# Three-layer edge-conditioned graph convolution with batch norm and max aggregation

A Trainium2 kernel in raw Bass, and a series of changes to it. Each change is traced through the code, then its result is given.

Edges lie in 128 partition streams, cut into 124 chunks of 26 columns that alternate between two slots. In each chunk Pool gathers the first `TG` columns from a table in HBM into `G[s]`, while PE looks up the other `TP` columns with one-hot matmuls into four `pG` banks, from which Vector's `pick` takes a maximum into `xe[s]`. In the convolution passes PE transposes `xe` and multiplies it by `edge_w`, and ACT copies the results into the remaining columns of `G[s]`. Vector then multiplies by the edge attributes, reduces, and runs a segmented scan whose rows SP stores. Hand-written semaphores order the engines: `s_idx` and `got` for gathers, `s_gath` and `s_pick` for the `pG` banks, `s_xt`, `s_xeT`, `s_prod` and `s_rowsG` for the product, and `s_pace`, which Pool raises between gathers and PE waits for.

## The inputs

The reference program's inputs, by name, type and shape:

~~~text
x: float32 [12500, 16]
src: int32 [412500]
dst: int32 [412500]
edge_attr_8: float32 [412500, 8]
edge_weight1: float32 [412500, 1]
L0_gnn_edge_w: float32 [3, 8, 256]
L0_gnn_edge_b: float32 [3, 256]
L0_gnn_root_w: float32 [3, 16, 16]
L0_gnn_root_b: float32 [3, 16]
L0_gnn_bn_gamma: float32 [2, 16]
L0_gnn_bn_beta: float32 [2, 16]
L0_gnn_pred_w: float32 [16, 16]
L0_gnn_pred_b: float32 [16]
L1_gnn_W: float32 [16, 16]
L1_gnn_b: float32 [16]
~~~

## The kernel

This version passes the check below. Parts that the changes do not touch are left out, as marked.

~~~python
import numpy as np
import concourse.bass as bass
from concourse import mybir
from contextlib import ExitStack
F32, BF16, F16, I32 = mybir.dt.float32, mybir.dt.bfloat16, mybir.dt.float16, mybir.dt.int32
F32R = mybir.dt.float32r
ALU = mybir.AluOpType
ACT = mybir.ActivationFunctionType
AX = mybir.AxisListType
P = 128
N, D, EF, E, LAYERS = 12500, 16, 8, 412500, 3
FB = EF + 1
ROW = FB * D
NB = -(-N // P)
NPAD = NB * P
LAST = N - (NB - 1) * P
T = 26
CHUNKS = 124
STREAM = T * CHUNKS
EPAD = P * STREAM
SLOTS = 2
GB = 7
GROUPS = NB // GB
CW = ROW + D
PER_BANK = 512 // CW
TP = 8
TH = 5
HALVES = ((0, TH), (TH, TP))
TG = T - TP
ZONES = 4
NEAR = 25
BANKS = 4
HEAD = 4
W0, W1, W2 = 104, 64, 62
PE_EDGES = TP * P
FAR = 2.0 ** 90
BIG = 1.5e38
LN_EPS = BN_EPS = 1e-5
assert EPAD >= E and E > (P - 1) * STREAM and GROUPS * GB == NB and GROUPS % SLOTS == 0
assert CHUNKS % SLOTS == 0 and CHUNKS <= P and ZONES * NEAR >= NB and TH * D <= P
assert W0 * W1 * W2 == EPAD and STREAM % W2 == 0
class Count:
    def __init__(self, sem):
        self.sem, self.n = sem, 0
def build(nc, io):
    ctx = ExitStack()
    def sb(name, shape, dt=F32):
        return ctx.enter_context(nc.sbuf_tensor(name, shape, dt))
    def sem(name):
        return Count(ctx.enter_context(nc.semaphore(name)))
    def slots(make, name, *a):
        return [make(f"{name}{s}", *a) for s in range(SLOTS)]
    with ctx:
        conv_table = nc.dram_tensor("conv_table", (NPAD, ROW), F32, kind="Internal").ap()
        max_table = nc.dram_tensor("max_table", (NPAD, D), F32, kind="Internal").ap()
        scanned = nc.dram_tensor("scanned", (EPAD, D), F32, kind="Internal").ap()
        key_rows = nc.dram_tensor("key_rows", (CHUNKS, PE_EDGES), F16, kind="Internal").ap()
        near_rows = nc.dram_tensor("near_rows", (CHUNKS, PE_EDGES), F16, kind="Internal").ap()
# ... lines 59 to 98 left out
        G = slots(sb, "gathered", [P, T, ROW])
# ... lines 100 to 112 left out
        dst = G[1][:, :, :].rearrange("p t c -> p (t c)")[:, 0:STREAM].bitcast(I32)
        pe_src, pe_tmp = (t[0:CHUNKS, :, :].rearrange("p b d -> p (b d)")[:, 0:PE_EDGES].bitcast(I32)
                          for t in (agg, tmp))
        hs = slots(sb, "hs", [P, GB * D + 1])
        hT = slots(sb, "hT", [GB * D + 1, P])
        rows = slots(sb, "rows", [P, GB, ROW])
        pT = [ctx.enter_context(nc.psum_tensor(f"pT{s}", [P, 512], F32)) for s in range(SLOTS)]
        pY = [ctx.enter_context(nc.psum_tensor(f"pY{s}", [P, 3, 512], F32)) for s in range(SLOTS)]
# ... lines 121 to 126 left out
        s_free = slots(sem, "s_free")
        s_idx = slots(sem, "s_idx")
        s_run = slots(sem, "s_run")
        s_runfree = slots(sem, "s_runfree")
        s_step = sem("s_step")
        s_found = sem("s_found")
        s_hs = slots(sem, "s_hs")
        s_tr = slots(sem, "s_tr")
        s_hT = slots(sem, "s_hT")
        s_mm = slots(sem, "s_mm")
        s_rows = slots(sem, "s_rows")
        s_rowsfree = slots(sem, "s_rowsfree")
        s_keys = sem("s_keys")
        s_hotk = slots(sem, "s_hotk")
        s_gath = sem("s_gath")
        s_pick = sem("s_pick")
        s_xt = sem("s_xt")
        s_xeT = sem("s_xeT")
        s_prod = sem("s_prod")
        s_rowsG = sem("s_rowsG")
        s_abs = sem("s_abs")
        s_pace = sem("s_pace")
        s_v = sem("s_v")
        s_p = sem("s_p")
        s_a = sem("s_a")
        s_tab = sem("s_tab")
        s_out = sem("s_out")
        tick = {e: sem(f"s_tick_{e}") for e in ("pool", "act", "dve", "pe", "sp")}
        programs = {e: [] for e in ("sync", "gpsimd", "scalar", "vector", "tensor")}
        def on(engine):
            return programs[engine].append
        def gate(eng, who, s, value):
            eng.wait_ge(s.sem, value)
            if who in ("pool", "act", "sp"):
                eng.sem_inc(tick[who].sem, 1)
        def bump(s, n=1):
            s.n += n
            return s.n
        first_loads = [(node_id, io["node_id"]), (row_first, io["row_first"]), (dst, io["dst"]), (x, io["x"]),
                       (ident, io["ident"]), (conv_w, io["conv_w"][0])]
        loads = [(pe_src, io["pe_src"]), (src, io["src"]), (lanes, io["lanes"]),
                 (real, io["real"]), (lin_w, io["lin_w"]), (gamma, io["gamma"]), (beta, io["beta"]),
                 (edge_i, io["borders"]), (zone_lane, io["zone_lane"]), (near_mask, io["near_mask"]),
                 (row_i, io["borders_row"]), (edge_w, io["edge_w"][0])]
        def sync_start(e):
            for lot, s in ((first_loads, s_first), (loads, s_in)):
                for tile, ap in lot:
                    e.dma_start(tile[tuple(slice(None) for _ in tile.shape)], ap).then_inc(s.sem, 16)
        on("sync")(sync_start)
        bump(s_in, 16 * len(loads))
        IN_ALL = s_in.n
        FIRST_ALL = bump(s_first, 16 * len(first_loads))
        def step(e, ins):
            ins.then_inc(s_step.sem, 1)
            s_step.n += 1
            e.wait_ge(s_step.sem, s_step.n)
        def tt(e, out, a, b, op):
            return e.tensor_tensor(out, a, b, op)
        INIT_ALL = 2 + 2 * SLOTS
        zone_f = nears[0][0:CHUNKS, :]
        def vector_start(e):
            e.memset(ones[:, :], 1.0).then_inc(s_init.sem, 1)
            for s in range(SLOTS):
                e.memset(hs[s][:, :], 1.0).then_inc(s_init.sem, 1)
                e.memset(run[s][:, :, :], 0.0).then_inc(s_init.sem, 1)
                e.sem_inc(s_free[s].sem, 1)
                if TP < 2 * TH:
                    e.memset(xe[s][:, TP * D:], 0.0)
                e.memset(parts[s][:, NB:ZONES * NEAR, :].bitcast(F32), 0.0)
            e.memset(carry[:, D:D + 1], 1.0).then_inc(s_init.sem, 1)
            e.wait_ge(s_first.sem, FIRST_ALL)
            e.wait_ge(s_init.sem, INIT_ALL)
        def vector_same(e):
            step(e, e.memset(same[:, 0:1], 0.0))
            e.tensor_tensor(same[:, 1:STREAM], dst[:, 1:STREAM], dst[:, 0:STREAM - 1], ALU.is_equal)
        def vector_masks(e):
# ... lines 203 to 225 left out
            step(e, e.tensor_scalar(pe_tmp, pe_tmp, 7, None, ALU.logical_shift_right))
            step(e, e.tensor_copy(keys[1][0:CHUNKS, :], pe_tmp))
            step(e, e.tensor_scalar(pe_src, pe_src, P - 1, None, ALU.bitwise_and))
            e.scalar_tensor_tensor(keys[0][0:CHUNKS, :], zone_f, float(P), pe_src, ALU.mult,
                                   ALU.add).then_inc(s_v.sem, 1)
        on("vector")(vector_start)
        on("vector")(vector_same)
        def masks_and_keys():
            on("vector")(vector_masks)
            v = bump(s_v)
            def sync_keys(e):
                e.wait_ge(s_v.sem, v)
                for ap, half in ((key_rows, keys[0]), (near_rows, keys[1])):
                    e.dma_start(ap, half[0:CHUNKS, :]).then_inc(s_keys.sem, 16)
                e.wait_ge(s_keys.sem, 32)
            on("sync")(sync_keys)
        def credits(name, engine, counts):
            def f(e):
                for c in counts:
                    e.sem_inc(c.sem, 1)
            on(engine)(f)
            for c in counts:
                c.n = 1
        for c in s_free:
            c.n = 1
        credits("sp", "sync", s_runfree + s_rowsfree)
        credits("pe", "tensor", s_tr + s_mm + [s_prod])
        credits("dve", "vector", [s_pick] * BANKS)
        s_pick.n = BANKS
# ... lines 255 to 259 left out
        def spread(t):
            return t.unsqueeze(2).to_broadcast([P, NB, D])
        def norm_relu():
            a0 = s_a.n
            bump(s_a)
            bump(s_v)
            v0 = s_v.n
            def vec(e):
# ... lines 268 to 276 left out
                step(e, tt(e, tmp[:, :, :], h[:, :, :], spread(stat2[:, :]), ALU.mult))
                step(e, e.tensor_scalar(h[:, :, :], tmp[:, :, :], 0.0, None, ALU.max))
            on("vector")(vec)
            def act(e):
                e.wait_ge(s_v.sem, v0)
                e.activation(stat[:, :], stat2[:, :], ACT.Sqrt).then_inc(s_a.sem, 1)
            on("scalar")(act)
            publish_h()
        def publish_h():
            bump(s_v)
            on("vector")(lambda e: e.memset(sink[:, :], 0.0).then_inc(s_v.sem, 1))
        def node_product(weights, width, out_fn, store, wait_weights=None):
            v_ready = s_v.n
            b = {k: [c.n for c in cs] for k, cs in
                 dict(hs=s_hs, tr=s_tr, hT=s_hT, mm=s_mm, rows=s_rows, rf=s_rowsfree).items()}
            per_bank = 512 // width if width * GB > 512 else GB
            pieces = [(k, min(per_bank, GB - k)) for k in range(0, GB, per_bank)]
            store_sems = slots(sem, f"s_store{len(programs['sync'])}_") if store else None
            it = GROUPS // SLOTS
            def act_stage(e, i, s):
                hf = h[:, :, :].rearrange("p b d -> p (b d)")
                e.copy(hs[s][:, 0:GB * D], hf[:, bass.ds((i * SLOTS + s) * GB * D, GB * D)]
                       ).then_inc(s_hs[s].sem, 1)
            def act_pair(e, i, more):
                for s in range(SLOTS):
                    gate(e, "act", s_tr[s], i + (b["tr"][s] + 1))
                    if more:
                        act_stage(e, i + 1, s)
                    gate(e, "act", s_mm[s], i + b["mm"][s])
                    e.copy(hT[s][:, :], pT[s][0:GB * D + 1, 0:P]).then_inc(s_hT[s].sem, 1)
            def act(e):
                e.wait_ge(s_v.sem, v_ready)
                for s in range(SLOTS):
                    e.wait_ge(s_tr[s].sem, b["tr"][s])
                    act_stage(e, 0, s)
                with e.Fori(0, it - 1) as i:
                    act_pair(e, i, True)
                act_pair(e, it - 1, False)
            on("scalar")(act)
            def pe_turn(e, i, s):
                gate(e, "pe", s_hs[s], i + (b["hs"][s] + 1))
                e.transpose(pT[s][0:GB * D + 1, 0:P], hs[s][:, :], ident[:, :]).then_inc(s_tr[s].sem, 1)
            def pe_pair(e, i, more):
                for s in range(SLOTS):
                    gate(e, "pe", s_hT[s], i + (b["hT"][s] + 1))
                    if more:
                        pe_turn(e, i + 1, s)
                    gate(e, "pe", s_rows[s], i + b["rows"][s])
                    for n, (k, m) in enumerate(pieces):
                        ins = e.matmul(pY[s][:, n, 0:m * width], hT[s][:, :],
                                       weights[:, k * width:(k + m) * width], start=True, stop=True)
                    ins.then_inc(s_mm[s].sem, 1)
            def pe(e):
                if wait_weights is not None:
                    e.wait_ge(wait_weights[0].sem, wait_weights[1])
                for s in range(SLOTS):
                    pe_turn(e, 0, s)
                with e.Fori(0, it - 1) as i:
                    pe_pair(e, i, True)
                pe_pair(e, it - 1, False)
            on("tensor")(pe)
            def vec(e):
                with e.Fori(0, GROUPS // SLOTS) as i:
                    for s in range(SLOTS):
                        gate(e, "dve", s_mm[s], i + b["mm"][s] + 1)
                        if store:
                            gate(e, "dve", s_rowsfree[s], i + b["rf"][s])
                        for n, (k, m) in enumerate(pieces):
                            ps = pY[s][:, n, 0:m * width].rearrange("p (b c) -> p b c", c=width)
                            ins = out_fn(e, s, ps, i * SLOTS + s, k, m)
                        ins.then_inc(s_rows[s].sem, 1)
            on("vector")(vec)
            if store:
                def sp(e):
                    with e.Fori(0, it) as i:
                        for s in range(SLOTS):
                            gate(e, "sp", s_rows[s], i + b["rows"][s] + 1)
                            e.dma_start(conv_rows[:, bass.ds((i * SLOTS + s) * GB, GB), :],
                                        rows[s][:, :, :]).then_inc(store_sems[s].sem, 16)
                        for s in range(SLOTS):
                            gate(e, "sp", store_sems[s], i * 16 + 16)
                            e.sem_inc(s_rowsfree[s].sem, 1)
                    e.sem_inc(s_tab.sem, 1)
                on("sync")(sp)
                bump(s_tab)
            for cs in (s_hs, s_tr, s_hT, s_mm, s_rows) + ((s_rowsfree,) if store else ()):
                for c in cs:
                    bump(c, it)
        def pool_gather(name, table, width, steps, iters, ready, paces=()):
            got = slots(sem, f"s_got_{name}")
            b_idx = [c.n for c in s_idx]
            def pool(e):
                for c, v in ready:
                    e.wait_ge(c.sem, v)
                with e.Fori(0, iters) as i:
                    for s in range(SLOTS):
                        gate(e, "pool", s_idx[s], i + (b_idx[s] + 1))
                        for t in range(steps):
                            if t in paces:
                                e.sem_inc(s_pace.sem, 1)
                            e.indirect_dma_start(
                                out=G[s][:, t, 0:width], out_offset=None, in_=table[:, :],
                                in_offset=bass.IndirectOffsetOnAxis(ap=idx[s][:, t:t + 1], axis=0)
                            ).then_inc(got[s].sem, 16)
            on("gpsimd")(pool)
            for c in s_free + s_idx:
                bump(c, iters)
            return got
        def node_gather(name, indices, indices_ready, table, width, ready, vec_group):
            b_free = [c.n for c in s_free]
            iters = GROUPS // SLOTS
            def act(e):
                e.wait_ge(s_v.sem, indices_ready)
                with e.Fori(0, iters) as i:
                    for s in range(SLOTS):
                        gate(e, "act", s_free[s], i + b_free[s])
                        e.copy(idx[s][:, 0:GB], indices[:, bass.ds((i * SLOTS + s) * GB, GB)]
                               ).then_inc(s_idx[s].sem, 1)
            on("scalar")(act)
            got = pool_gather(name, table, width, GB, iters, ready)
            def vec(e):
                with e.Fori(0, iters) as i:
                    for s in range(SLOTS):
                        gate(e, "dve", got[s], (i + 1) * (16 * GB))
                        vec_group(e, i, s)
            on("vector")(vec)
        def load_keys(e, keyed, n, s):
            for tile, ap, k in ((keys[s], key_rows, P), (nears[s], near_rows, P)):
                e.dma_start(tile[0:k, :], ap[bass.ds(n, 1), :].to_broadcast([k, PE_EDGES])
                            ).then_inc(keyed[s].sem, 16)
# ... lines 407 to 416 left out
        def hots_begin(e, keyed, i, s, b_abs):
            gate(e, "act", keyed[s], i * 32 + 32)
            hot_zones(e, i * SLOTS + s, s, (0, 1), b_abs)
        def hots_end(e, i, s, b_abs):
            hot_zones(e, i * SLOTS + s, s, (2, 3), b_abs)
            e.activation(not_near[s][:, :], nears[s][:, :], ACT.Abs,
                         bias=zone_lane[:, ZONES:ZONES + 1], scale=FAR).then_inc(s_hotk[s].sem, 1)
# ... lines 424 to 426 left out
            def sp(e):
                for s in range(SLOTS):
                    if b_hotk[s]:
                        e.wait_ge(s_hotk[s].sem, b_hotk[s])
                    load_keys(e, keyed, s, s)
                for s in range(SLOTS):
                    e.wait_ge(s_hotk[s].sem, b_hotk[s] + 1)
                    load_keys(e, keyed, SLOTS + s, s)
            on("sync")(sp)
            return keyed
        def first_hots(keyed):
            b_gath, b_abs = s_gath.n, s_abs.n
            def act(e):
                if b_gath:
                    e.wait_ge(s_gath.sem, b_gath)
                for s in range(SLOTS):
                    hots_begin(e, keyed, 0, s, b_abs)
                    hots_end(e, 0, s, b_abs)
            on("scalar")(act)
        def edges(name, table, width, attr_dram, attr_width, ready, is_max, v_parts, keyed):
            iters = CHUNKS // SLOTS
            first, last = (0, 0), (iters - 1, 1)
            b_free, b_run, b_rf, b_hotk = ([c.n for c in cs] for cs in (s_free, s_run, s_runfree, s_hotk))
            b_gath, b_pick, b_xt, b_xeT, b_prod, b_rg, b_abs = (
                c.n for c in (s_gath, s_pick, s_xt, s_xeT, s_prod, s_rowsG, s_abs))
            b_pace = s_pace.n
            loaded = slots(sem, f"s_attr_{name}")
            stored = slots(sem, f"s_stored_{name}")
            def after(c):
                i, s = c
                return (i, 1) if s == 0 else (i + 1, 0)
            def number(c):
                return c[0] * SLOTS + c[1]
            def load_attr(e, c):
                i, s = c
                gate(e, "sp", s_free[s], i + b_free[s])
                e.dma_start(attr[s][:, :, 0:attr_width].rearrange("p t f -> p (t f)")
                            if attr_width == EF else attr1[s],
                            attr_dram[:, bass.ds(number(c) * T * attr_width, T * attr_width)]
                            ).then_inc(loaded[s].sem, 16)
            def run_stored(e, i, s):
                gate(e, "sp", stored[s], i * 16 + 16)
                e.sem_inc(s_runfree[s].sem, 1)
            def sp_body(e, c, more_keys, more_attr, before):
                i, s = c
                if more_keys:
                    gate(e, "sp", s_hotk[s], i + (b_hotk[s] + 2))
                    load_keys(e, keyed, number(c) + 2 * SLOTS, s)
                if more_attr:
                    load_attr(e, (i + 1, s))
                gate(e, "sp", s_run[s], i + b_run[s] + 1)
                e.dma_start(scanned_rows[:, bass.ds(number(c) * T * D, T * D)],
                            run[s][:, :, :].rearrange("p t d -> p (t d)")).then_inc(stored[s].sem, 16)
                if before is not None:
                    run_stored(e, *before)
            def sp(e):
# ... lines 483 to 485 left out
                sp_body(e, (0, 1), True, True, (0, 0))
                with e.Fori(1, iters - 2) as i:
                    sp_body(e, (i, 0), True, True, (i - 1, 1))
                    sp_body(e, (i, 1), True, True, (i, 0))
                sp_body(e, (iters - 2, 0), False, True, (iters - 3, 1))
                sp_body(e, (iters - 2, 1), False, True, (iters - 2, 0))
                sp_body(e, (iters - 1, 0), False, False, (iters - 2, 1))
                sp_body(e, (iters - 1, 1), False, False, (iters - 1, 0))
                run_stored(e, iters - 1, 1)
                e.sem_inc(s_tab.sem, 1)
            on("sync")(sp)
            bump(s_tab)
            def since_bank(j):
                if j >= BANKS:
                    return BANKS
                return TP + j - max(k for k in range(TP) if k % BANKS == j)
            def pe_step(e, c, j):
                i, s = c
                bank = j % BANKS
                gate(e, "pe", s_pick, number(c) * TP + (b_pick + j - since_bank(j) + 1))
                for z in range(ZONES):
                    for k, part in enumerate(parts):
                        e.matmul(pG[bank], hot_key[s][:, z, j * P:(j + 1) * P],
                                 part[:, z * NEAR:(z + 1) * NEAR, :], start=(z == 0 and k == 0), stop=False)
                e.matmul(pG[bank], not_near[s][:, j * P:(j + 1) * P], near_mask[:, :, :],
                         start=False, stop=True).then_inc(s_gath.sem, 1)
            def pe_turn(e, c, half):
                if is_max:
                    return
                a, b = HALVES[half]
                gate(e, "pe", s_pick, number(c) * TP + (b + b_pick))
                e.transpose(pT[0][0:TH * D, 0:P], xe[c[1]][:, a * D:(a + TH) * D], ident[:, :]
                            ).then_inc(s_xt.sem, 1)
            def pe_product(e, c, half):
                if is_max:
                    return
                gate(e, "pe", s_xeT, number(c) * 2 + (half + 1 + b_xeT))
                if not (c is first and half == 0 and b_rg == 0):
                    gate(e, "pe", s_rowsG, number(c) * 2 + (half + b_rg))
                for q, (k, m) in enumerate(pieces_of(half)):
                    ins = e.matmul(pE[:, q, 0:m * ROW], xeT[:, :], edge_w[:, k * ROW:(k + m) * ROW],
                                   start=True, stop=True)
                ins.then_inc(s_prod.sem, 1)
            def pe_hots(e, c):
                gate(e, "pe", s_hotk[c[1]], c[0] + (b_hotk[c[1]] + 1))
            def pe_pace(e, c, k):
                gate(e, "pe", s_pace, number(c) * TP + (b_pace + k + 1))
            def pe_body(e, c1, c2):
                for j in range(HEAD, HEAD + 2):
                    pe_pace(e, c1, j - HEAD)
                    pe_step(e, c1, j)
                pe_turn(e, c1, 0)
                for j in range(HEAD + 2, TP - 1):
                    pe_pace(e, c1, j - HEAD)
                    pe_step(e, c1, j)
                pe_product(e, c1, 0)
                pe_pace(e, c1, TP - 1 - HEAD)
                pe_step(e, c1, TP - 1)
                if c2 is not None:
                    pe_hots(e, c2)
                    for j in range(2):
                        pe_pace(e, c1, TP - HEAD + j)
                        pe_step(e, c2, j)
                pe_turn(e, c1, 1)
                if c2 is not None:
                    for j in range(2, HEAD):
                        pe_pace(e, c1, TP - HEAD + j)
                        pe_step(e, c2, j)
                pe_product(e, c1, 1)
            rows_taken = [c.n for c in s_rows]
            def pe(e):
                e.wait_ge(s_v.sem, v_parts)
                for s in range(SLOTS):
                    e.wait_ge(s_rows[s].sem, rows_taken[s])
                pe_hots(e, first)
                for j in range(HEAD):
                    pe_step(e, first, j)
                pe_body(e, first, (0, 1))
                with e.Fori(0, iters - 1) as i:
                    pe_body(e, (i, 1), (i + 1, 0))
                    pe_body(e, (i + 1, 0), (i + 1, 1))
                pe_body(e, last, None)
            on("tensor")(pe)
            def act_turn(e, c, half):
                if is_max:
                    return
                gate(e, "act", s_xt, number(c) * 2 + (half + 1 + b_xt))
                gate(e, "act", s_prod, number(c) * 2 + (half + b_prod))
                e.copy(xeT[:, :], pT[0][0:TH * D, 0:P]).then_inc(s_xeT.sem, 1)
            def act_rows(e, c, half):
# ... lines 576 to 578 left out
                gate(e, "act", s_free[s], i + b_free[s])
                gate(e, "act", s_prod, number(c) * 2 + (half + 1 + b_prod))
                at = TG + HALVES[half][0]
                for q, (k, m) in enumerate(pieces_of(half)):
                    ins = e.copy(G[s][:, at + k:at + k + m, :],
                                 pE[:, q, 0:m * ROW].rearrange("p (t c) -> p t c", c=ROW))
                ins.then_inc(s_rowsG.sem, 1)
            def act_body(e, c1, c2, c3):
                if c2 is not None:
                    hots_end(e, *c2, b_abs)
                act_turn(e, c1, 0)
                act_rows(e, c1, 0)
                if c3 is not None:
                    gate(e, "act", s_gath, number(c1) * TP + (TP + b_gath))
                    hots_begin(e, keyed, *c3, b_abs)
                act_turn(e, c1, 1)
                act_rows(e, c1, 1)
            def act(e):
                act_body(e, (0, 0), None, (1, 0))
                act_body(e, (0, 1), (1, 0), (1, 1))
                with e.Fori(1, iters - 1) as i:
                    act_body(e, (i, 0), (i, 1), (i + 1, 0))
                    act_body(e, (i, 1), (i + 1, 0), (i + 1, 1))
                act_body(e, (iters - 1, 0), last, None)
                act_body(e, last, None, None)
            on("scalar")(act)
            def pick(e, c, j):
                i, s = c
                gate(e, "dve", s_gath, number(c) * TP + (b_gath + j + 1))
                e.tensor_reduce(xe[s][:, j * D:(j + 1) * D], pG[j % BANKS].rearrange("p (r d) -> p d r", d=D),
                                AX.X, ALU.max).then_inc(s_pick.sem, 1)
            MARKS = 2 if is_max else 4
            base = [0]
            def body(e, c, c1, c2, got):
                i, s = c
                n = number(c)
                marks = [0]
                g = G[s]
                def mark(ins):
                    ins.then_inc(s_step.sem, 1)
                    marks[0] += 1
                    return marks[0]
                def need(k):
                    gate(e, "dve", s_step, n * MARKS + (base[0] + k))
                def next_picks(*js):
                    for j in js:
                        if c1 is not None and j < TP:
                            pick(e, c1, j)
                def head_picks(*js):
                    for j in js:
                        if c2 is not None:
                            pick(e, c2, j)
                def pool_columns_read():
                    if c2 is not None:
                        indices(e, (i + 1, s))
                def all_read():
                    e.sem_inc(s_free[s].sem, 1)
                next_picks(4, 5)
                gate(e, "dve", got[s], i * (16 * TG) + 16 * TG)
                gate(e, "dve", loaded[s], i * 16 + 16)
                if is_max:
                    by = attr1[s].unsqueeze(2).to_broadcast([P, T, D])
                    m_g = mark(tt(e, msg[:, 0:TG, :], g[:, 0:TG, 0:D], by[:, 0:TG, :], ALU.mult))
                    next_picks(6)
                    gate(e, "dve", s_pick, n * TP + (TP + b_pick))
                    m_p = mark(tt(e, msg[:, TG:T, :], xe[s][:, 0:TP * D].rearrange("p (t d) -> p t d", d=D),
                                  by[:, TG:T, :], ALU.mult))
                    need(m_g)
                    pool_columns_read()
# ... lines 648 to 651 left out
                else:
                    def product(a, b):
                        g4 = g[:, a:b, :].rearrange("p t (d f) -> p t d f", f=FB)[:, :, :, 0:EF]
                        return mark(tt(e, g4, g4, attr[s][:, a:b, :].unsqueeze(2).to_broadcast(
                            [P, b - a, D, EF]), ALU.mult))
                    def total(a, b):
                        return mark(e.tensor_reduce(
                            msg[:, a:b, :].rearrange("p t d -> p (t d)"),
                            g[:, a:b, :].rearrange("p t (d f) -> p (t d) f", f=FB), AX.X, ALU.add))
                    m_g = product(0, TG)
                    next_picks(6)
                    gate(e, "dve", s_rowsG, n * 2 + (2 + b_rg))
                    m_p = product(TG, T)
                    next_picks(7)
                    need(m_g)
                    m_tg = total(0, TG)
                    next_picks(8)
                    need(m_tg)
                    pool_columns_read()
                    need(m_p)
                    m_tp = total(TG, T)
                    next_picks(9)
                    need(m_tp)
                    all_read()
                head_picks(0)
                gate(e, "dve", s_runfree[s], i + b_rf[s])
                flags = same[:, bass.ds(n * T, T)]
                for d in range(D):
                    ins = e.tensor_tensor_scan(run[s][:, :, d], flags, msg[:, :, d],
                                               run[1 - s][:, T - 1, d:d + 1],
                                               ALU.add if is_max else ALU.mult,
                                               ALU.max if is_max else ALU.add)
                    if d == D - 1:
                        ins.then_inc(s_run[s].sem, 1)
                    if d % 8 == 7:
                        head_picks(1 + d // 8)
                head_picks(3)
                gate(e, "dve", s_run[s], i + (b_run[s] + 1))
                assert marks[0] == MARKS
            got = pool_gather(name, table, width, TG, iters, ready, [k * TG // TP for k in range(TP)])
            def indices(e, c):
                i, s = c
                return e.tensor_scalar(idx[s][:, 0:TG], src[:, bass.ds(number(c) * T, TG)],
                                       0.0, None, ALU.add).then_inc(s_idx[s].sem, 1)
            def vec(e):
                base[0] = s_step.n
                for s in range(SLOTS):
                    e.wait_ge(s_free[s].sem, b_free[s])
                    indices(e, (0, s))
                for j in range(TP):
                    pick(e, (0, 0), j)
                for j in range(HEAD):
                    pick(e, (0, 1), j)
                with e.Fori(0, iters - 1) as i:
                    body(e, (i, 0), (i, 1), (i + 1, 0), got)
                    body(e, (i, 1), (i + 1, 0), (i + 1, 1), got)
                body(e, (iters - 1, 0), last, None, got)
                body(e, last, None, None, got)
                s_step.n += MARKS * CHUNKS
            on("vector")(vec)
            for cc in s_run + s_runfree + s_hotk:
                bump(cc, iters)
            bump(s_abs, CHUNKS * ZONES * 2)
            bump(s_pace, CHUNKS * TP)
            for cc in (s_gath, s_pick):
                bump(cc, CHUNKS * TP)
            if not is_max:
                for cc in (s_xt, s_xeT, s_prod, s_rowsG):
                    bump(cc, 2 * CHUNKS)
        def pieces_of(half):
            m = HALVES[half][1] - HALVES[half][0]
            return [(k, min(3, m - k)) for k in range(0, m, 3)]
        def parts_of_h():
            v = bump(s_v)
            def vec(e):
                step(e, e.tensor_copy(parts[0][:, 0:NB, :], h[:, :, :]))
                step(e, tt(e, tmp[:, :, :], h[:, :, :], parts[0][:, 0:NB, :].bitcast(F32), ALU.subtract))
                e.tensor_copy(parts[1][:, 0:NB, :], tmp[:, :, :]).then_inc(s_v.sem, 1)
            on("vector")(vec)
            return v
        attr1 = [a[:, :, :].rearrange("p t f -> p (t f)")[:, 0:T] for a in attr]
        def hand_over_vec():
            v = bump(s_v)
            on("vector")(lambda e: e.memset(sink[:, :], 0.0).then_inc(s_v.sem, 1))
            return v
        def last_of(e, level, width):
            r = rank[:, level, :]
            step(e, e.tensor_scalar(r, r, -1.0, 0.0, ALU.add, ALU.max))
            if level:
                step(e, e.scalar_tensor_tensor(r, rank[:, level - 1, :], float(width), r, ALU.mult, ALU.add))
        def compare(e, entries, blocks, nodes_of, out, room=0):
            shape = [P, blocks, entries.shape[2]]
            hit = carry_hi[:, :, :].rearrange("p b d -> p (b d)")[:, room:room + blocks * shape[2]].rearrange(
                "p (b w) -> p b w", b=blocks)
            ins = tt(e, hit, entries, nodes_of.unsqueeze(2).to_broadcast(shape), ALU.is_le)
            return ins, lambda: e.tensor_reduce(out, hit, AX.X, ALU.add)
        HALF = NB // 2
        found = [k[:, :, :].rearrange("p t c -> p (t c)").bitcast(I32)[:, 0:HALF * W1] for k in G]
        def look_up_start():
            v = bump(s_v)
            per = NB // GROUPS * 2
            def vec(e):
                for b in range(0, NB, per):
                    first, count = compare(e, row_first[:, :].unsqueeze(1).to_broadcast([P, per, W0]), per,
                                           node_id[:, b:b + per], rank[:, 0, b:b + per])
                    step(e, first)
                    step(e, count())
                last_of(e, 0, None)
                e.tensor_copy(rank_i[:, :], rank[:, 0, :]).then_inc(s_v.sem, 1)
            on("vector")(vec)
            def pool(e):
                e.wait_ge(s_v.sem, v)
                for b in range(NB):
                    e.indirect_dma_start(
                        out=found[b // HALF][:, b % HALF * W1:(b % HALF + 1) * W1], out_offset=None,
                        in_=io["pieces"][:, :],
                        in_offset=bass.IndirectOffsetOnAxis(ap=rank_i[:, b:b + 1], axis=0)
                    ).then_inc(s_found.sem, 16)
            on("gpsimd")(pool)
        def look_up_pieces():
            v = bump(s_v)
            def vec(e):
                e.wait_ge(s_found.sem, 16 * NB)
# ... lines 775 to 785 left out
        def look_up_edges(pieces_ready):
            def chunk(e, i, s):
                cols = bass.ds((i * SLOTS + s) * GB, GB)
                rows_i = G[s][:, 0:GB, 0:W2].bitcast(I32)
                first, count = compare(e, rows_i, GB, node_id[:, cols], rank[:, 2, cols],
                                       s * GB * W2)
                first.then_inc(s_free[s].sem, 1)
                gate(e, "dve", s_free[s], i + (b_free[s] + 1))
                count()
            b_free = [c.n for c in s_free]
            node_gather("look", rank_i, pieces_ready,
                        io["dst"].rearrange("p (k w) -> (p k) w", w=W2).bitcast(F32), W2, [], chunk)
            v = bump(s_v)
            def vec(e):
                step(e, e.memset(sink[:, :], 0.0))
                last_of(e, 2, W2)
                e.tensor_copy(ends_i[:, :], rank[:, 2, :]).then_inc(s_v.sem, 1)
            on("vector")(vec)
            return v
        def nodes(name, is_max, ends_ready):
            run_last = run[(CHUNKS - 1) % SLOTS]
            run_v = s_run[(CHUNKS - 1) % SLOTS].n
            tab = s_tab.n
            p0, v0 = s_p.n, s_v.n
            bump(s_p, 3)
            bump(s_v, 3)
            def vec_carry(e):
                e.wait_ge(s_run[(CHUNKS - 1) % SLOTS].sem, run_v)
                e.tensor_copy(state[:, :], run_last[:, T - 1, :]).then_inc(s_v.sem, 1)
                e.wait_ge(s_p.sem, p0 + 1)
# ... lines 816 to 832 left out
            rows_b = [c.n for c in s_rows]
            def pe(e):
                e.wait_ge(s_v.sem, v0 + 1)
                e.transpose(pT[0][0:D, 0:P], state[:, :], ident[:, :]).then_inc(s_p.sem, 1)
# ... lines 837 to 849 left out
            def chunk(e, i, s):
                flat = agg[:, :, :].rearrange("p b d -> p (b d)")
                e.tensor_copy(flat[:, bass.ds((i * SLOTS + s) * GB * D, GB * D)].rearrange("p (b d) -> p b d", d=D),
                              G[s][:, 0:GB, 0:D]).then_inc(s_free[s].sem, 1)
# ... lines 854 to 875 left out
        def batch_norm(layer):
# ... lines 877 to 881 left out
            def pads_to_zero(e, t):
                step(e, e.tensor_scalar(t[:, NB - 1, :], t[:, NB - 1, :], real[:, 0:1], None, ALU.mult))
            def over_blocks(t):
                return t.unsqueeze(1).to_broadcast([P, NB, D])
# ... lines 886 to 906 left out
            on("vector")(vec)
            def pe(e):
                for k in range(2):
                    e.wait_ge(s_v.sem, v0 + 1 + k)
                    e.matmul(pT[0][:, 0:D], ones[:, :], bn[:, 0, :], start=True, stop=True
                             ).then_inc(s_p.sem, 1)
            on("tensor")(pe)
            def act(e):
                e.wait_ge(s_v.sem, v0 + 3)
                e.activation(bn[:, 2, :], bn[:, 1, :], ACT.Sqrt).then_inc(s_a.sem, 1)
# ... lines 917 to 925 left out
                def load_w(e, prod=prod, nxt=nxt):
                    e.wait_ge(s_prod.sem, prod)
                    e.dma_start(conv_w[:, :], io["conv_w"][nxt]).then_inc(s_w.sem, 16)
                    e.dma_start(edge_w[:, :], io["edge_w"][nxt]).then_inc(s_w.sem, 16)
                on("sync")(load_w)
                bump(s_w, 32)
            def conv_out(e, s, ps, g, k, m):
                e.tensor_copy(rows[s][:, k:k + m, :], ps[:, :, 0:ROW])
                flat = root[:, :, :].rearrange("p b d -> p (b d)")
                return e.tensor_copy(flat[:, bass.ds(g * (GB * D) + k * D, m * D)].rearrange(
                    "p (b d) -> p b d", d=D), ps[:, :, ROW:CW])
# ... lines 937 to 954 left out
                def last_relu(e):
                    step(e, tt(e, agg[:, :, :], agg[:, :, :], root[:, :, :], ALU.add))
                    step(e, e.tensor_scalar(h[:, :, :], agg[:, :, :], 0.0, None, ALU.max))
                on("vector")(last_relu)
                publish_h()
        def residual_out(e, s, ps, g, k, m):
            flat = x[:, :, :].rearrange("p b d -> p (b d)")
            there = flat[:, bass.ds(g * (GB * D), GB * D)]
            return e.tensor_tensor(there, there, ps.rearrange("p b c -> p (b c)"), ALU.add)
        node_product(lin_w[:, 0, :], D, residual_out, False)
        all_rows = [c.n for c in s_rows]
        def order_x(e):
            for s in range(SLOTS):
                e.wait_ge(s_rows[s].sem, all_rows[s])
# ... lines 969 to 973 left out
        def store_h(e):
            e.wait_ge(s_v.sem, h_ready)
            e.dma_start(max_table.rearrange("(b p) c -> p b c", p=P), h[:, :, :]).then_inc(max_stored.sem, 16)
        on("sync")(store_h)
        def to_max(e):
            step(e, e.tensor_scalar(same[:, :], same[:, :], BIG, -BIG, ALU.mult, ALU.add))
# ... lines 980 to 982 left out
        def take_agg(e):
            step(e, e.tensor_copy(h[:, :, :], agg[:, :, :]))
# ... lines 985 to 988 left out
        def write_out(e):
            for s in range(SLOTS):
                e.wait_ge(s_rows[s].sem, done[s])
            e.dma_start(io["out"], x[:, :, :]).then_inc(s_out.sem, 16)
            e.wait_ge(s_out.sem, 16)
        on("sync")(write_out)
        block = ctx.enter_context(nc.Block())
        def attach(decorate, name):
            @decorate
            def _(e):
                for f in programs[name]:
                    f(e)
# ... lines 1001 to 1005 left out
def kernel(**inputs):
    import concourse.bacc as _bacc
    from concourse.bass_utils import run_bass_kernel_spmd as _run
    def streams(a, fill):
        a = np.asarray(a).reshape(E, -1)
        out = np.full((EPAD, a.shape[1]), fill, a.dtype)
        out[:E] = a
        return out.reshape(P, -1)
    def diagonal(n, blocks, width, bias):
        out = np.zeros((n * D + 1, n * width), np.float32)
        for b in range(n):
            out[b * D:(b + 1) * D, b * width:(b + 1) * width] = blocks
            out[n * D, b * width:(b + 1) * width] = bias
        return out
# ... lines 1020 to 1063 left out
    io = {k[3:]: nc.dram_tensor(k, v.shape, mybir.dt.from_np(v.dtype), kind="ExternalInput").ap()
          for k, v in arrays.items()}
    io["out"] = nc.dram_tensor("out", (P, NB, D), F32, kind="ExternalOutput").ap()
# ... lines 1067 to 1070 left out
~~~

## The check

Each version is built for the chip and then run in the instruction-level simulator with its race detector on. The run must end, and the outputs must be finite and agree with the reference within bounds. A version can fail by a data race (a PSUM bank conflict among them), a semaphore race, a deadlock, NaN or inf, wrong values, a read of memory that it has not written, or a refusal by the build. The simulator fills memory that was never written with NaN and refuses most reads of bytes that still belong to an earlier tile.

## Change 1, to the kernel above

~~~diff
--- before.py
+++ after.py
@@ -145,7 +145,6 @@
         s_prod = sem("s_prod")
         s_rowsG = sem("s_rowsG")
         s_abs = sem("s_abs")
-        s_pace = sem("s_pace")
         s_v = sem("s_v")
         s_p = sem("s_p")
         s_a = sem("s_a")
@@ -362,7 +361,7 @@
             for cs in (s_hs, s_tr, s_hT, s_mm, s_rows) + ((s_rowsfree,) if store else ()):
                 for c in cs:
                     bump(c, it)
-        def pool_gather(name, table, width, steps, iters, ready, paces=()):
+        def pool_gather(name, table, width, steps, iters, ready):
             got = slots(sem, f"s_got_{name}")
             b_idx = [c.n for c in s_idx]
             def pool(e):
@@ -372,8 +371,6 @@
                     for s in range(SLOTS):
                         gate(e, "pool", s_idx[s], i + (b_idx[s] + 1))
                         for t in range(steps):
-                            if t in paces:
-                                e.sem_inc(s_pace.sem, 1)
                             e.indirect_dma_start(
                                 out=G[s][:, t, 0:width], out_offset=None, in_=table[:, :],
                                 in_offset=bass.IndirectOffsetOnAxis(ap=idx[s][:, t:t + 1], axis=0)
@@ -449,7 +446,6 @@
             b_free, b_run, b_rf, b_hotk = ([c.n for c in cs] for cs in (s_free, s_run, s_runfree, s_hotk))
             b_gath, b_pick, b_xt, b_xeT, b_prod, b_rg, b_abs = (
                 c.n for c in (s_gath, s_pick, s_xt, s_xeT, s_prod, s_rowsG, s_abs))
-            b_pace = s_pace.n
             loaded = slots(sem, f"s_attr_{name}")
             stored = slots(sem, f"s_stored_{name}")
             def after(c):
@@ -528,28 +524,21 @@
                 ins.then_inc(s_prod.sem, 1)
             def pe_hots(e, c):
                 gate(e, "pe", s_hotk[c[1]], c[0] + (b_hotk[c[1]] + 1))
-            def pe_pace(e, c, k):
-                gate(e, "pe", s_pace, number(c) * TP + (b_pace + k + 1))
             def pe_body(e, c1, c2):
                 for j in range(HEAD, HEAD + 2):
-                    pe_pace(e, c1, j - HEAD)
                     pe_step(e, c1, j)
                 pe_turn(e, c1, 0)
                 for j in range(HEAD + 2, TP - 1):
-                    pe_pace(e, c1, j - HEAD)
                     pe_step(e, c1, j)
                 pe_product(e, c1, 0)
-                pe_pace(e, c1, TP - 1 - HEAD)
                 pe_step(e, c1, TP - 1)
                 if c2 is not None:
                     pe_hots(e, c2)
                     for j in range(2):
-                        pe_pace(e, c1, TP - HEAD + j)
                         pe_step(e, c2, j)
                 pe_turn(e, c1, 1)
                 if c2 is not None:
                     for j in range(2, HEAD):
-                        pe_pace(e, c1, TP - HEAD + j)
                         pe_step(e, c2, j)
                 pe_product(e, c1, 1)
             rows_taken = [c.n for c in s_rows]
@@ -688,7 +677,7 @@
                 head_picks(3)
                 gate(e, "dve", s_run[s], i + (b_run[s] + 1))
                 assert marks[0] == MARKS
-            got = pool_gather(name, table, width, TG, iters, ready, [k * TG // TP for k in range(TP)])
+            got = pool_gather(name, table, width, TG, iters, ready)
             def indices(e, c):
                 i, s = c
                 return e.tensor_scalar(idx[s][:, 0:TG], src[:, bass.ds(number(c) * T, TG)],
@@ -712,7 +701,6 @@
             for cc in s_run + s_runfree + s_hotk:
                 bump(cc, iters)
             bump(s_abs, CHUNKS * ZONES * 2)
-            bump(s_pace, CHUNKS * TP)
             for cc in (s_gath, s_pick):
                 bump(cc, CHUNKS * TP)
             if not is_max:
~~~

The change removes the semaphore `s_pace`, Pool's increments of it and every `pe_pace` wait on the tensor queue. Two things are to be checked: whether `s_pick`, `s_hotk`, `s_xeT` and `s_rowsG` alone order each PE write of `pG`, `pT[0]` and `pE` after the last read of it, and whether no access relied on `s_pace` for its order against Pool's gathers.

With `TP` = 8 and `BANKS` = 4, `since_bank(j)` is 4 for every j. Step m = 8 × number(c) + j waits for `s_pick` at `b_pick` + m − 3, the count once pick m − 4, the last reader of that `pG` bank, has finished; the four credits cover the first steps. After each transpose into `pT[0]`, `pe_product` waits for `s_xeT`, raised by ACT's copy out of `pT[0]`, before the next `pe_turn`. Except for the first product of the first pass, it also waits for `s_rowsG` at `number(c) * 2 + (half + b_rg)`, so the previous half has left `pE`. `pe_hots` holds the reads of `hot_key[s]`. None of these counts involves `s_pace`.

Pool writes `G[s][:, t, 0:width]` for t below 18 and reads `idx[s]`; PE's edge work touches neither. Vector reads those columns after `got[s]` holds all 288 increments of the trip, ACT writes columns 18 to 25, and within a pass `indices` rewrites `idx[s]` only after `need(m_tg)`, or `need(m_g)` in the max pass. Waits and increments go together, so no wait is left without a producer and every access keeps its order.

Verdict: it passes the check.

Result: the version passed the check.

## Change 2, on top of change 1

~~~diff
--- before.py
+++ after.py
@@ -524,21 +524,29 @@
                 ins.then_inc(s_prod.sem, 1)
             def pe_hots(e, c):
                 gate(e, "pe", s_hotk[c[1]], c[0] + (b_hotk[c[1]] + 1))
+            def pe_pace(e, c, k):
+                gathers = max(1, k * TG // TP)
+                gate(e, "pe", got[c[1]], c[0] * (16 * TG) + 16 * gathers)
             def pe_body(e, c1, c2):
                 for j in range(HEAD, HEAD + 2):
+                    pe_pace(e, c1, j - HEAD)
                     pe_step(e, c1, j)
                 pe_turn(e, c1, 0)
                 for j in range(HEAD + 2, TP - 1):
+                    pe_pace(e, c1, j - HEAD)
                     pe_step(e, c1, j)
                 pe_product(e, c1, 0)
+                pe_pace(e, c1, TP - 1 - HEAD)
                 pe_step(e, c1, TP - 1)
                 if c2 is not None:
                     pe_hots(e, c2)
                     for j in range(2):
+                        pe_pace(e, c1, TP - HEAD + j)
                         pe_step(e, c2, j)
                 pe_turn(e, c1, 1)
                 if c2 is not None:
                     for j in range(2, HEAD):
+                        pe_pace(e, c1, TP - HEAD + j)
                         pe_step(e, c2, j)
                 pe_product(e, c1, 1)
             rows_taken = [c.n for c in s_rows]
~~~

The change puts `pe_pace` back before the edge matmuls, now waiting for part of a chunk's gathers through `got[c[1]]`. Two things are to be checked: whether every count asked of `got[c[1]]` is reached by gathers whose `idx` columns do not depend on the waiting PE step, and whether waiting between the increments of several outstanding gathers on one semaphore is free of a semaphore race.

`indices(e, (0, s))` writes both slots' `idx` before any `pick`, so the first 36 gathers need no edge matmul of their pass. For a later chunk n of a convolution pass, `pool_columns_read()` runs in `body` of chunk n − 2, after picks 4 to 7 of chunk n − 1 and both `s_rowsG` counts of chunk n − 2. The PE work behind these stands in the two `pe_body` calls before the one that waits on chunk n. The counts asked for are 1, 2, 4, 6, 9, 11, 13 and 15 gathers of 18, all reached. No circle closes here.

Those 18 gathers follow a single `gate(e, "pool", s_idx[s], ...)` and all raise `got[s]` by 16, with nothing awaited between them. The first `pe_pace`, for chunk (0, 0), asks `got[0]` for 16 while up to 288 are outstanding. Nothing ties those 16 to the first gather: increments of any gather in flight count alike. The wait has several possible producers, which is a semaphore race.

On a chip the held `pe_step` reads no byte of `G`, so its values would stand; the check still rejects the wait.

Verdict: it fails with a semaphore race.

Result: the version failed with a semaphore race.

~~~text
SemaphoreRace: PE (I-5915) waits for semaphore $154 s_got_conv00 >= 16, which can be met by Pool (I-1195) (incremented it to 16) and also by Pool (I-1237) (incremented it to 240): on hardware the wait may pass after either.
~~~

## Change 3, to the kernel above

~~~diff
--- before.py
+++ after.py
@@ -23,7 +23,7 @@
 GROUPS = NB // GB
 CW = ROW + D
 PER_BANK = 512 // CW
-TP = 8
+TP = 7
 TH = 5
 HALVES = ((0, TH), (TH, TP))
 TG = T - TP
~~~

The change lowers `TP` from 8 to 7, so each chunk has seven columns looked up by matmul and nineteen gathered by Pool. Two things are to be checked: whether `since_bank` makes each `pe_step` wait for the pick that last read its `pG` bank when seven steps share four banks, and whether the second half's transpose reads only written columns of `xe`.

With `TP` = 7, `since_bank` gives 3, 3, 3, 7 for j = 0 to 3 and 4 for j = 4 to 6. Step 0 of chunk n waits for `s_pick` at `b_pick` + 7n − 2, the count after pick 4 of the chunk before, bank 0's last reader. Step 3 waits for `b_pick` + 7n − 3, the count after that chunk's pick 3, since step 7 no longer exists. Step 4 waits for `b_pick` + 7n + 1, after pick 0 of its own chunk. Vector picks 4, 5, 6 of one chunk and then 0 to 3 of the next, in counting order; `j < TP` drops `next_picks(7)`.

`HALVES` becomes (0, 5) and (5, 7). The second `pe_turn` reads `xe` columns 80 to 159: picks 5 and 6 write 80 to 111, and `e.memset(xe[s][:, TP * D:], 0.0)` has zeroed 112 onward. Its `s_pick` wait covers all seven picks.

Pool's pace points are 0, 2, 5, 8, 10, 13 and 16, seven increments for the seven `pe_pace` waits per chunk. ACT's halves fill `G` columns 19 to 23 and 24 to 25, beside the 19 gathered. Every bank wait and column holds.

Verdict: it passes the check.

Result: the version passed the check.
